# Transformer layer: layernorm, grouped attention, LoRA SwiGLU feed-forward, gated residual output

A Trainium2 kernel in raw Bass, and a series of changes to it. Each change is traced through the code, then its result is given.

The kernel runs in stages, each with its own `ExitStack` of buffers and semaphores and one program per engine. `project` normalises `x` and writes transposed hi and lo halves and the q, k and v scratch; `fold_weights` adds the LoRA product to the gate, up and down weights. `feed_forward` loops over chunks of 512 tokens with `Fori`: the tensor engine makes the gate, up and down products in PSUM, the scalar engine takes tanh, and the vector engine forms `gated`, `hid` and `yo`. `attention` runs rounds over three buffers, with row maxima of round `i + 1` computed beside the exponentials and context products of round `i`. Within a stage, order between engines comes from semaphore counts, some of which start with a credit given by a gpsimd `memset`.

## The inputs

The reference program's inputs, by name, type and shape:

~~~text
L0_attn_x: float32 [2, 1024, 512]
L0_attn_Wq: float32 [512, 512]
L0_attn_Wkv: float32 [512, 256]
L0_attn_Wo: float32 [512, 512]
L0_attn_bo: float32 [512]
L0_ffn_gate_w: float32 [1376, 512]
L0_ffn_up_w: float32 [1376, 512]
L0_ffn_down_w: float32 [512, 1376]
L0_ffn_gate_a: float32 [16, 512]
L0_ffn_gate_b: float32 [1376, 16]
L0_ffn_up_a: float32 [16, 512]
L0_ffn_up_b: float32 [1376, 16]
L0_ffn_down_a: float32 [16, 1376]
L0_ffn_down_b: float32 [512, 16]
~~~

## The kernel

This version passes the check below. Parts that the changes do not touch are left out, as marked.

~~~python
from contextlib import ExitStack
import concourse.bass as bass
from concourse import mybir
F32 = mybir.dt.float32
F32R = mybir.dt.float32r
ACT = mybir.ActivationFunctionType
ALU = mybir.AluOpType
AX = mybir.AxisListType
P = 128
LOWEST = -3.0e38
DMA = 16
class Pool:
    def __init__(self, nc, ctx, stage):
        self.nc, self.ctx, self.stage = nc, ctx, stage
    def sbuf(self, name, shape, dt=F32):
        return self.ctx.enter_context(self.nc.sbuf_tensor(f"{self.stage}_{name}", shape, dt))
    def psum(self, name):
        return self.ctx.enter_context(self.nc.psum_tensor(f"{self.stage}_{name}", [P, 512], F32))
    def sem(self, name):
        return self.ctx.enter_context(self.nc.semaphore(f"{self.stage}_{name}"))
def matmul_hi_lo(pe, out, lhs_hi, lhs_lo, rhs_hi, rhs_lo, start, stop):
    pe.matmul(out, lhs_hi, rhs_hi, start=start, stop=False)
    pe.matmul(out, lhs_hi, rhs_lo, start=False, stop=False)
    return pe.matmul(out, lhs_lo, rhs_hi, start=False, stop=stop)
def identity(pool_engine, tile, made):
    pool_engine.memset(tile[:, :], 0.0).then_inc(made, 1)
    pool_engine.wait_ge(made, 1)
    pool_engine.affine_select(out=tile[:, :], in_=tile[:, :], compare_op=ALU.not_equal, fill=1.0,
                              base=0, pattern=[[-1, P]], channel_multiplier=1).then_inc(made, 1)
def project(nc, x, Wq, Wkv, s, dims):
    TOK, D, H, G, HD, T = dims["TOK"], dims["D"], dims["H"], dims["G"], dims["HD"], dims["T"]
    C = 512
    NCH, KT, TT = TOK // C, D // P, C // P
    QB = H * HD // P
    NB = QB + 1
    with ExitStack() as ctx:
# ... lines 37 to 79 left out
        LN_STEPS = 8
        block = ctx.enter_context(nc.Block())
        @block.sync
        def _(sp):
            def load_x(c):
                if c >= 2:
                    sp.wait_ge(xn_ready, c - 1)
                sp.dma_start(x_in[:, c % 2], x_rows[c]).then_inc(x_landed[c % 2], DMA)
            load_x(0)
            sp.dma_start(wq[:, :, :], Wq.rearrange("(k p) n -> p k n", p=P)).then_inc(w_landed, DMA)
            sp.dma_start(wkv[:, :, :, :, :].rearrange("p k g a e -> p k (g a e)"),
                         Wkv.rearrange("(k p) n -> p k n", p=P)).then_inc(w_landed, DMA)
            load_x(1)
            for c in range(NCH):
                b, t0 = divmod(c * C, T)
                sp.wait_ge(xT_lo, KT * (c + 1))
                for src, dst in ((xTh, s["xT_hi"]), (xTl, s["xT_lo"])):
                    sp.dma_start(dst[c], src[:, c % 2].bitcast(F32)).then_inc(xT_stored[c % 2], DMA)
                for blk in range(NB):
                    n = NB * c + blk
                    sp.wait_ge(p_lo, n + 1)
                    hi = ph[:, n % 2].bitcast(F32)
                    lo = pl[:, n % 2].bitcast(F32)
                    if blk < QB:
                        dst = s["q"][b, blk * (P // HD):(blk + 1) * (P // HD), :, :, t0:t0 + C]
                        parts = (hi, hi, lo)
                    else:
                        dst = s["k"][:, b, :, :, t0:t0 + C]
                        parts = (hi, lo, hi)
                    for j, part in enumerate(parts):
                        sp.dma_start(dst[:, j], part).then_inc(p_stored[n % 2], DMA)
                sp.wait_ge(v_copied, c + 1)
                sp.dma_start(s["v"][:, b].rearrange("g p t e -> p g t e")[:, :, t0 // P:t0 // P + TT],
                             vs[:, c % 2]).then_inc(v_stored[c % 2], DMA)
                if c + 2 < NCH:
                    load_x(c + 2)
            for i in range(2):
                sp.wait_ge(xT_stored[i], 2 * DMA * NCH // 2)
                sp.wait_ge(p_stored[i], 3 * DMA * NB * NCH // 2)
                sp.wait_ge(v_stored[i], DMA * NCH // 2)
        @block.gpsimd
        def _(pool):
            identity(pool, ident, id_made)
        @block.vector
        def _(dve):
            def layernorm(c):
                base = LN_STEPS * c
                sl = c % 2
                def step(k, ins):
                    ins.then_inc(ln, 1)
                    dve.wait_ge(ln, base + k + 1)
# ... lines 131 to 137 left out
                ve, std, y, a, r = (small[:, k] for k in range(5))
                step(2, dve.tensor_scalar(ve, mv[:, :, 1], 1e-5, None, ALU.add))
                dve.wait_ge(std_ready, c + 1)
                step(3, dve.reciprocal(y, std))
                step(4, dve.tensor_tensor(a, y, y, ALU.mult))
                step(5, dve.tensor_tensor(r, a, ve, ALU.mult))
                step(6, dve.tensor_scalar(a, r, -0.5, 1.5, ALU.mult, ALU.add))
                step(7, dve.tensor_tensor(r, y, a, ALU.mult))
                if c >= 2:
# ... lines 147 to 154 left out
            dve.tensor_tensor(wkl[:, :, :, :], wkv[:, :, :, 0], wkh[:, :, :, :], ALU.subtract).then_inc(w_lo, 1)
            for c in range(NCH):
                for k in range(KT):
                    n = KT * c + k
                    dve.wait_ge(xT_hi, n + 1)
                    dve.tensor_tensor(xTl[:, c % 2, k], xT[:, c % 2, k], xTh[:, c % 2, k],
                                      ALU.subtract).then_inc(xT_lo, 1)
                if c + 1 < NCH:
                    layernorm(c + 1)
                for blk in range(NB):
# ... lines 165 to 168 left out
        def _(act):
            def root(c):
                act.wait_ge(ln, LN_STEPS * c + 3)
                nc.scalar.activation(small[:, 1], small[:, 0], ACT.Sqrt).then_inc(std_ready, 1)
            root(0)
            act.wait_ge(w_landed, 2 * DMA)
            nc.scalar.activation(wqh[:, :, :], wq[:, :, :], ACT.Copy)
            nc.scalar.activation(wv[:, :, :, :], wkv[:, :, :, 1], ACT.Copy)
            nc.scalar.activation(wkh[:, :, :, :], wkv[:, :, :, 0], ACT.Copy).then_inc(w_hi, 1)
            for c in range(NCH):
                if c >= 2:
                    act.wait_ge(v_done, c - 1)
                    act.wait_ge(xT_stored[c % 2], 2 * DMA * (c // 2))
                for k in range(KT):
                    n = KT * c + k
                    act.wait_ge(turned, n + 1)
                    nc.scalar.activation(xT[:, c % 2, k], tb[n % 2][:, :], ACT.Copy)
                    nc.scalar.activation(xTh[:, c % 2, k], tb[n % 2][:, :], ACT.Copy).then_inc(xT_hi, 1)
                if c + 1 < NCH:
                    root(c + 1)
                for blk in range(NB):
                    n = NB * c + blk
                    act.wait_ge(p_done, n + 1)
                    act.wait_ge(p_stored[n % 2], 3 * DMA * (n // 2))
                    nc.scalar.activation(ph[:, n % 2], pb[n % 4][:, :], ACT.Copy).then_inc(p_hi, 1)
                act.wait_ge(v_done, c + 1)
                act.wait_ge(v_stored[c % 2], DMA * (c // 2))
                nc.scalar.activation(vs[:, c % 2].rearrange("p g t e -> p t g e"),
                                     vb[c % 2][:, :].rearrange("p (t g e) -> p t g e", t=TT, g=G),
                                     ACT.Copy).then_inc(v_copied, 1)
        @block.tensor
        def _(pe):
# ... lines 201 to 212 left out
            pe.wait_ge(w_lo, 2)
            for c in range(NCH):
                sl = c % 2
                pe.wait_ge(xT_lo, KT * (c + 1))
# ... lines 217 to 234 left out
                mm.then_inc(v_done, 1)
                if c + 1 < NCH:
                    turn(c + 1)
def fold_weights(nc, w, lora, out, dims):
    D, F, R = dims["D"], dims["F"], dims["R"]
    KT = D // P
    NH = -(-F // P)
    rows = [min(P, F - P * h) for h in range(NH)]
    FULL = F // P
    with ExitStack() as ctx:
# ... lines 245 to 267 left out
        NGU = 2 * NH
        N = NGU + NH
# ... lines 270 to 273 left out
        def _(sp):
            for i, n in enumerate(("gate", "up")):
                sp.dma_start(a_gu[:, i], lora[n + "_a"]).then_inc(small_landed, DMA)
                b = lora[n + "_b"]
                sp.dma_start(b_gu[:, i, 0:FULL], b[0:FULL * P].rearrange("(h p) r -> p h r", p=P))\
                    .then_inc(small_landed, DMA)
                sp.dma_start(b_gu[0:rows[-1], i, FULL], b[FULL * P:F]).then_inc(small_landed, DMA)
            sp.dma_start(a_d[:, :], lora["down_a"]).then_inc(small_landed, DMA)
            sp.dma_start(b_d[:, :, :], lora["down_b"].rearrange("(k p) r -> p k r", p=P)).then_inc(small_landed, DMA)
            for n in range(N):
                if n >= 3:
                    sp.wait_ge(eff_done if n - 3 < NGU else turned, n - 2)
                h = n % NH
                hp = rows[h]
                if n < NGU:
                    sp.dma_start(raw[0:hp, n % 3], w["gate" if n < NH else "up"][h * P:h * P + hp])\
                        .then_inc(raw_landed[n % 3], DMA)
                else:
                    sp.dma_start(raw[:, n % 3].rearrange("p (k h) -> p k h", k=KT)[:, :, 0:hp],
                                 w["down"].rearrange("(k p) h -> p k h", p=P)[:, :, h * P:h * P + hp])\
                        .then_inc(raw_landed[n % 3], DMA)
        @block.gpsimd
        def _(pool):
            identity(pool, ident, id_made)
        @block.tensor
        def _(pe):
# ... lines 300 to 348 left out
        def _(act):
            act.wait_ge(b_turned, 1)
            for i in range(2):
                for q in range(3):
                    w_ = min(512, F - 512 * q)
                    nc.scalar.activation(bT_gu[:, i, 512 * q:512 * q + w_], bank[3 * i + q][0:R, 0:w_],
                                         ACT.Copy).then_inc(b_copied, 1)
            nc.scalar.activation(bT_d[:, :], bank[6][0:R, :], ACT.Copy).then_inc(b_copied, 1)
            for n in range(NGU):
                h = n % NH
                hp = rows[h]
                act.wait_ge(turned, n + 1)
                dst = out["gate_hi" if n < NH else "up_hi"]
                nc.scalar.activation(dst[:, :, h * P:h * P + hp],
                                     bank[2 + n % 2][:, :].rearrange("p (k h) -> p k h", k=KT)[:, :, 0:hp],
                                     ACT.Copy).then_inc(hi_done, 1)
            for n in range(NGU, N):
                h = n % NH
                hp = rows[h]
                act.wait_ge(turned, n + 1)
                if n >= NGU + 2:
                    act.wait_ge(eff_done, n - 1)
                nc.scalar.activation(turned_sb[0:hp, n % 2], bank[4 + n % 2][0:hp, :], ACT.Copy).then_inc(copied, 1)
                act.wait_ge(eff_done, n + 1)
                nc.scalar.activation(out["down_hi"][0:hp, h], eff[0:hp, n % 2], ACT.Copy).then_inc(hi_done, 1)
        @block.vector
        def _(dve):
            def effective(n):
                h = n % NH
                hp = rows[h]
                dve.wait_ge(lora_done, n + 1)
                if n < NGU:
                    dve.wait_ge(raw_landed[n % 3], DMA * (n // 3 + 1))
                    if n >= 2:
                        dve.wait_ge(turned, n - 1)
                    dve.tensor_tensor(eff[0:hp, n % 2], bank[n % 2][0:hp, :], raw[0:hp, n % 3], ALU.add)\
                        .then_inc(eff_done, 1)
                else:
                    dve.wait_ge(copied, n - NGU + 1)
                    dve.wait_ge(turned, n - 1)
                    dve.tensor_tensor(eff[0:hp, n % 2], bank[n % 2][0:hp, :], turned_sb[0:hp, n % 2], ALU.add)\
                        .then_inc(eff_done, 1)
            def low(n):
                h = n % NH
                hp = rows[h]
                dve.wait_ge(hi_done, n + 1)
                if n < NGU:
                    k = "gate" if n < NH else "up"
                    dve.tensor_tensor(out[k + "_lo"][:, :, h * P:h * P + hp],
                                      bank[2 + n % 2][:, :].rearrange("p (k h) -> p k h", k=KT)[:, :, 0:hp],
                                      out[k + "_hi"][:, :, h * P:h * P + hp], ALU.subtract).then_inc(lo_done, 1)
                else:
                    dve.tensor_tensor(out["down_lo"][0:hp, h], eff[0:hp, n % 2], out["down_hi"][0:hp, h],
                                      ALU.subtract).then_inc(lo_done, 1)
            for n in range(NGU + 1):
                if n < NGU:
                    effective(n)
                if n >= 1:
                    low(n - 1)
            for n in range(NGU, N):
                effective(n)
                low(n)
def feed_forward(nc, w, s, dims):
    TOK, D, F = dims["TOK"], dims["D"], dims["F"]
    C = 512
    NCH, KT, TT = TOK // C, D // P, C // P
    NH = -(-F // P)
    rows = [min(P, F - P * h) for h in range(NH)]
    with ExitStack() as ctx:
        m = Pool(nc, ctx, "ffn")
        xh = m.sbuf("x_hi", [P, KT, C], F32R)
        xl = m.sbuf("x_lo", [P, KT, C], F32R)
        th = m.sbuf("tanh", [P, 2, C])
        gated = m.sbuf("gated", [P, C])
        hid = m.sbuf("hid", [P, 2, C])
        hh = m.sbuf("hid_hi", [P, 2, C], F32R)
        hl = m.sbuf("hid_lo", [P, 2, C], F32R)
        yt = m.sbuf("y_tanh", [P, 2, D])
        yo = m.sbuf("y_out", [P, 2, D])
        gb = [m.psum(f"gate{i}") for i in range(2)]
        ub = [m.psum(f"up{i}") for i in range(2)]
        acc = [m.psum(f"acc{i}") for i in range(TT)]
        x_landed = m.sem("x_landed")
        g_done = m.sem("g_done")
        u_done = m.sem("u_done")
        th_done = m.sem("th_done")
        gated_done = m.sem("gated_done")
        hid_done = m.sem("hid_done")
        hh_done = m.sem("hh_done")
        hl_done = m.sem("hl_done")
        down_done = m.sem("down_done")
        yt_done = m.sem("yt_done")
        yo_done = m.sem("yo_done")
        y_stored = [m.sem(f"y_stored{i}") for i in range(2)]
        start = m.sem("start")
        g_dst = s["g"].rearrange("(c t p) d -> c t p d", p=P, t=TT)
        block = ctx.enter_context(nc.Block())
        @block.gpsimd
        def _(pool):
            pool.memset(th[:, 0, 0:2], 0.0).then_inc(gated_done, 2)
            pool.memset(th[:, 1, 0:2], 0.0).then_inc(hid_done, 2)
            pool.memset(th[:, 1, 2:4], 0.0).then_inc(down_done, 2)
            pool.memset(th[:, 0, 2:4], 0.0).then_inc(start, 1)
        @block.sync
        def _(sp):
            with sp.Fori(0, NCH) as c:
                sp.wait_ge(u_done, NH * c)
                sp.dma_start(xh[:, :, :].bitcast(F32), s["xT_hi"][bass.ds(c, 1)].rearrange("o p k n -> (o p) k n"))\
                    .then_inc(x_landed, DMA)
                sp.dma_start(xl[:, :, :].bitcast(F32), s["xT_lo"][bass.ds(c, 1)].rearrange("o p k n -> (o p) k n"))\
                    .then_inc(x_landed, DMA)
                for t in range(TT):
                    sp.wait_ge(yo_done, TT * c + (t + 1))
                    sp.dma_start(g_dst[bass.ds(c, 1), t].rearrange("o p d -> (o p) d"), yo[:, t % 2])\
                        .then_inc(y_stored[t % 2], DMA)
            for i in range(2):
                sp.wait_ge(y_stored[i], DMA * NCH * TT // 2)
        @block.tensor
        def _(pe):
            def down(c, h):
                hp = rows[h]
                pe.wait_ge(hl_done, NH * c + (h + 1))
                if h == 0:
                    pe.wait_ge(yo_done, TT * c)
                for t in range(TT):
                    lh, ll = (v[0:hp, h % 2, t * P:(t + 1) * P] for v in (hh, hl))
                    mm = matmul_hi_lo(pe, acc[t][:, :], lh, ll, w["down_hi"][0:hp, h], w["down_lo"][0:hp, h],
                                      h == 0, h == NH - 1)
                mm.then_inc(down_done, 1)
            with pe.Fori(0, NCH) as c:
                pe.wait_ge(x_landed, 2 * DMA * (c + 1))
                for h in range(NH):
                    hp = rows[h]
                    back = 0 if h == 0 else 1
                    for bank, kind, free, done in ((gb, "gate", gated_done, g_done), (ub, "up", hid_done, u_done)):
                        pe.wait_ge(free, NH * c + (h + 2 - back))
                        for k in range(KT):
                            wh, wl = (w[kind + p_][:, k, h * P:h * P + hp] for p_ in ("_hi", "_lo"))
                            mm = matmul_hi_lo(pe, bank[h % 2][0:hp, :], wh, wl, xh[:, k], xl[:, k],
                                              k == 0, k == KT - 1)
                        mm.then_inc(done, 1)
                    if h >= 1:
                        down(c, h - 1)
                down(c, NH - 1)
        @block.scalar
        def _(act):
            act.wait_ge(start, 1)
            with act.Fori(0, NCH) as c:
                for h in range(NH):
                    hp = rows[h]
                    act.wait_ge(g_done, NH * c + (h + 1))
                    nc.scalar.activation(th[0:hp, h % 2], gb[h % 2][0:hp, :], ACT.Tanh, scale=0.5)\
                        .then_inc(th_done, 1)
                    act.wait_ge(hid_done, NH * c + (h + 3))
                    act.wait_ge(down_done, NH * c + (h + 2 if h == 0 else h + 1))
                    nc.scalar.activation(hh[0:hp, h % 2], hid[0:hp, h % 2], ACT.Copy).then_inc(hh_done, 1)
                act.wait_ge(down_done, NH * c + (NH + 2))
                for t in range(TT):
                    if t >= 2:
                        act.wait_ge(yo_done, TT * c + (t - 1))
                    nc.scalar.activation(yt[:, t % 2], acc[t][:, :], ACT.Tanh, scale=0.5).then_inc(yt_done, 1)
        @block.vector
        def _(dve):
            with dve.Fori(0, NCH) as c:
                for h in range(NH):
                    hp = rows[h]
                    dve.wait_ge(th_done, NH * c + (h + 1))
                    dve.scalar_tensor_tensor(out=gated[0:hp], in0=th[0:hp, h % 2], scalar=1.0, in1=gb[h % 2][0:hp, :],
                                             op0=ALU.add, op1=ALU.mult).then_inc(gated_done, 1)
                    dve.wait_ge(gated_done, NH * c + (h + 3))
                    dve.wait_ge(u_done, NH * c + (h + 1))
                    dve.scalar_tensor_tensor(out=hid[0:hp, h % 2], in0=gated[0:hp], scalar=0.5, in1=ub[h % 2][0:hp, :],
                                             op0=ALU.mult, op1=ALU.mult).then_inc(hid_done, 1)
                    dve.wait_ge(hh_done, NH * c + (h + 1))
                    dve.tensor_tensor(hl[0:hp, h % 2], hid[0:hp, h % 2], hh[0:hp, h % 2], ALU.subtract)\
                        .then_inc(hl_done, 1)
                for t in range(TT):
                    dve.wait_ge(yt_done, TT * c + (t + 1))
                    dve.wait_ge(y_stored[t % 2], (TT // 2) * DMA * c + DMA * (t // 2))
                    dve.scalar_tensor_tensor(out=yo[:, t % 2], in0=yt[:, t % 2], scalar=1.0, in1=acc[t][:, :],
                                             op0=ALU.add, op1=ALU.mult).then_inc(yo_done, 1)
JOBS = [
    [(0, 0, 512, 0, 0), (3, 384, 512, 896, 128), (1, 128, 512, 512, 0)],
    [(0, 512, 1024, 0, 0), (1, 512, 1024, 512, 0)],
    [(2, 512, 1024, 0, 0), (3, 512, 1024, 512, 0)],
    [(4, 512, 1024, 0, 0), (7, 896, 1024, 896, 128), (5, 640, 1024, 512, 0)],
    [(2, 256, 512, 0, 0), (6, 768, 1024, 256, 0)],
]
JOB_COLS = [1024, 1024, 1024, 1024, 512]
DIAGONAL = [[0, 512, 896], [], [], [0, 512, 896], [0, 256]]
UNITS = [
    (0, 0, 256, 0, 0, True), (1, 0, 256, 128, 0, True), (2, 0, 384, 256, 0, True), (3, 0, 512, 384, 0, True),
    (4, 0, 512, 512, 0, False), (4, 512, 256, 0, 1, True),
    (5, 0, 512, 512, 0, False), (5, 512, 256, 128, 1, True),
    (6, 0, 512, 512, 0, False), (6, 512, 384, 256, 1, True),
    (7, 0, 512, 512, 0, False), (7, 512, 512, 384, 1, True),
]
def attention(nc, s, dims):
    B, G, HD, REP, T = dims["B"], dims["G"], dims["HD"], dims["REP"], dims["T"]
    N = B * G
    QT = T // P
    ROWS = 3 * HD
    AUG = ROWS + 2
    NBUF = 3
    NJ = len(JOBS)
    SLOTS = NJ * REP
    NU = len(UNITS) * REP
    MASKED = [j for j in range(NJ) if DIAGONAL[j]]
    LOADS = REP + 2 + 1
    with ExitStack() as ctx:
        m = Pool(nc, ctx, "att")
        q = m.sbuf("q", [P, NBUF, 2, T], F32R)
        k = m.sbuf("k", [P, NBUF, T], F32R)
        v = m.sbuf("v", [P, NBUF, QT, 2, HD])
        prob = m.sbuf("prob", [P, 3, REP, 1024])
        o_sb = m.sbuf("o_sb", [P, NBUF, T])
        ident = m.sbuf("ident", [P, P])
        tri = m.sbuf("tri", [P, P])
        takes_wait = m.sbuf("takes_wait", [P, NJ])
        dve_wait = m.sbuf("dve_wait", [P, 2])
        credit = m.sbuf("credit", [P, 8])
        junk = m.sbuf("junk", [P, 2, P])
        part = m.sbuf("part_max", [P, REP, QT, 3])
        neg = m.sbuf("neg_max", [P, REP, QT])
        neg_pad = m.sbuf("neg_pad", [P, P])
        neg_parts = neg_pad[:, 0:REP * 2 * QT].rearrange("p (h a t) -> p h a t", h=REP, a=2)
        neg_rows = m.sbuf("neg_rows", [REP * 2 * QT, P])
        sb_ = [m.psum(f"s{i}") for i in range(2)]
        st = [ctx.enter_context(nc.psum_tensor(f"att_st{i}", [P, 1024], F32)) for i in range(2)]
        ob = [m.psum(f"o{i}") for i in range(2)]
        id_made = m.sem("id_made")
        tri_made = m.sem("tri_made")
        const = m.sem("const")
        loaded = [m.sem(f"loaded{i}") for i in range(NBUF)]
        s_done = m.sem("s_done")
        s_read = m.sem("s_read")
        m_step = m.sem("m_step")
        m_split = m.sem("m_split")
        m_turned = m.sem("m_turned")
        m_copied = m.sem("m_copied")
        m_landed = m.sem("m_landed")
        st_done = m.sem("st_done")
        exp_done = m.sem("exp_done")
        masked = m.sem("masked")
        pv_done = m.sem("pv_done")
        o_copied = m.sem("o_copied")
        o_stored = [m.sem(f"o_stored{i}") for i in range(NBUF)]
        q_dram = s["q"].rearrange("b h j e t -> (b h) (j e) t")
        k_dram = s["k"].rearrange("g b j e t -> (g b) (j e) t")
        v_dram = s["v"].rearrange("g b p t e -> (g b) p t e")
        block = ctx.enter_context(nc.Block())
        def head_rows(h, n):
            return slice(64 * (h % 2), 64 * (h % 2) + n)
        @block.gpsimd
        def _(pool):
            pool.memset(k[:, :, :].bitcast(F32), 1.0).then_inc(const, 1)
            pool.memset(v[:, :, :, :, :], 1.0).then_inc(const, 1)
            pool.memset(part[:, :, :, :], LOWEST).then_inc(const, 1)
            pool.memset(neg_pad[:, :], 0.0).then_inc(const, 1)
            pool.memset(tri[:, :], 0.0).then_inc(tri_made, 1)
            pool.wait_ge(tri_made, 1)
            pool.affine_select(out=tri[:, :], in_=tri[:, :], compare_op=ALU.is_ge, fill=LOWEST,
                               base=0, pattern=[[-1, P]], channel_multiplier=1).then_inc(tri_made, 1)
            identity(pool, ident, id_made)
            pool.memset(credit[:, 0:2], 0.0).then_inc(s_read, 2)
            pool.memset(credit[:, 2:4], 0.0).then_inc(exp_done, 2)
            pool.memset(credit[:, 4:6], 0.0).then_inc(pv_done, 3)
            pool.memset(credit[:, 6:8], 0.0).then_inc(const, 1)
            def mask(t, u):
                i = NBUF * t + u
                for j in MASKED:
                    slot = (NJ * u + j) % 3
                    pool.wait_ge(exp_done, SLOTS * i + (REP * (j + 1) + 2))
                    pool.tensor_tensor(takes_wait[:, j:j + 1], tri[:, 0:1], tri[:, 0:1], ALU.add)
                    for col in DIAGONAL[j]:
                        blk = prob[:, slot, :, col:col + P]
                        ins = pool.affine_select(out=blk, in_=blk, compare_op=ALU.is_ge, fill=0.0, base=0,
                                                 pattern=[[0, REP], [1, P]], channel_multiplier=-1)
                    ins.then_inc(masked, 1)
            with pool.Fori(0, N // NBUF) as t:
                for u in range(NBUF):
                    mask(t, u)
            mask(N // NBUF, 0)
        @block.sync
        def _(sp):
            def load(i, u):
                for h in range(REP):
                    sp.dma_start(q[head_rows(h, ROWS), u, h // 2].bitcast(F32),
                                 q_dram[bass.ds(REP * i + h, 1)].rearrange("o r t -> (o r) t"))\
                        .then_inc(loaded[u], DMA)
                for h in range(2):
                    sp.dma_start(k[head_rows(h, ROWS), u].bitcast(F32),
                                 k_dram[bass.ds(i, 1)].rearrange("o r t -> (o r) t")).then_inc(loaded[u], DMA)
                sp.dma_start(v[:, u, :, 0], v_dram[bass.ds(i, 1)].rearrange("o p t e -> (o p) t e"))\
                    .then_inc(loaded[u], DMA)
            def put_max(i, u):
                sp.wait_ge(m_copied, i + 1)
                for h in range(REP):
                    r0 = 64 * (h % 2) + ROWS
                    sp.dma_start(q[r0:r0 + 2, u, h // 2].bitcast(F32).rearrange("r (a n) -> r a n", n=P),
                                 neg_rows[2 * QT * h:2 * QT * (h + 1), :]).then_inc(m_landed, DMA)
            def store(i, u, t):
                sp.wait_ge(o_copied, i + 1)
                sp.dma_start(s["o"][bass.ds(i, 1)].rearrange("o p t -> (o p) t"), o_sb[:, u])\
                    .then_inc(o_stored[u], DMA)
            sp.wait_ge(const, 5)
            load(0, 0)
            load(1, 1)
            put_max(0, 0)
            def round_(t, u, more=True):
                i = NBUF * t + u
                if more:
                    sp.wait_ge(pv_done, NJ * i + 3)
                    load(i + 2, (u + 2) % NBUF)
                put_max(i + 1, (u + 1) % NBUF)
                store(i, u, t)
            with sp.Fori(0, N // NBUF - 1) as t:
                for u in range(NBUF):
                    round_(t, u)
            t = N // NBUF - 1
            for u in range(NBUF):
                round_(t, u, more=NBUF * t + u + 2 < N)
            store(N - 1, 0, N // NBUF)
            for u in range(NBUF):
                sp.wait_ge(o_stored[u], DMA * (N // NBUF + (u == 0)))
        @block.tensor
        def _(pe):
            def score_unit(i, t, u, w):
                pair, rest = divmod(w, 2 * len(UNITS))
                spec, odd = divmod(rest, 2)
                h = 2 * pair + odd
                qt, k0, wd, *_ = UNITS[spec]
                if w == 0:
                    pe.wait_ge(loaded[u], LOADS * DMA * (t + 1))
                    pe.wait_ge(m_copied, i)
                pe.wait_ge(s_read, NU * i + (w + 1))
                r = head_rows(h, ROWS)
                pe.matmul(sb_[w % 2][:, 0:wd], q[r, u, h // 2, qt * P:(qt + 1) * P], k[r, u, k0:k0 + wd],
                          start=True, stop=True).then_inc(s_done, 1)
            def turn_max(i):
                pe.wait_ge(m_split, i + 1)
                pe.transpose(sb_[0][:, 0:P], neg_pad[:, :], ident[:, :]).then_inc(m_turned, 1)
            def scores_t(i, u, j, h):
                n = REP * j + h
                pe.wait_ge(exp_done, SLOTS * i + (n + 1))
                r = head_rows(h, AUG)
                for kt, q0, q1, col, more in JOBS[j]:
                    mm = pe.matmul(st[n % 2][:, col - more:col + q1 - q0], k[r, u, kt * P:(kt + 1) * P],
                                   q[r, u, h // 2, q0 - more:q1], start=True, stop=True)
                mm.then_inc(st_done, 1)
            def context(i, u, j):
                slot = (NJ * u + j) % 3
                if DIAGONAL[j]:
                    pe.wait_ge(masked, len(MASKED) * i + (MASKED.index(j) + 1))
                else:
                    pe.wait_ge(exp_done, SLOTS * i + (REP * (j + 1) + 2))
                if j == 0:
                    pe.wait_ge(o_copied, i)
                for kt, q0, q1, col, _ in JOBS[j]:
                    for h in range(REP):
                        c, a = divmod(q0, 512)
                        mm = pe.matmul(ob[c][32 * h:32 * h + 2 * HD, a:a + q1 - q0],
                                       v[:, u, kt].rearrange("p a e -> p (a e)"),
                                       prob[:, slot, h, col:col + q1 - q0],
                                       start=kt == 0, stop=j == NJ - 1)
                mm.then_inc(pv_done, 1)
            def round_(t, u, more=True):
                i = NBUF * t + u
                nt, nu = (t, u + 1) if u + 1 < NBUF else (t + 1, 0)
                pe.wait_ge(m_landed, REP * DMA * (i + 1))
                w = 0
                for j in range(NJ):
                    for h in range(REP):
                        if more:
                            for _ in range(3):
                                if w < NU:
                                    score_unit(i + 1, nt, nu, w)
                                    w += 1
                        scores_t(i, u, j, h)
                    if j >= 1:
                        context(i, u, j - 1)
                if more:
                    turn_max(i + 1)
                context(i, u, NJ - 1)
            pe.wait_ge(id_made, 2)
            for w in range(NU):
                score_unit(0, 0, 0, w)
            turn_max(0)
            with pe.Fori(0, N // NBUF) as t:
                for u in range(NBUF):
                    round_(t, u)
            round_(N // NBUF, 0, more=False)
        @block.scalar
        def _(act):
            def copy_max(i):
                act.wait_ge(m_turned, i + 1)
                act.wait_ge(m_landed, REP * DMA * i)
                nc.scalar.activation(neg_rows[:, :], sb_[0][0:REP * 2 * QT, 0:P], ACT.Copy).then_inc(m_copied, 1)
            def round_(t, u, more=True):
                i = NBUF * t + u
                for j in range(NJ):
                    slot = (NJ * u + j) % 3
                    act.wait_ge(pv_done, NJ * i + (j + 1))
                    for h in range(REP):
                        n = REP * j + h
                        act.wait_ge(st_done, SLOTS * i + (n + 1))
                        nc.scalar.activation(prob[:, slot, h, 0:JOB_COLS[j]], st[n % 2][:, 0:JOB_COLS[j]], ACT.Exp,
                                             scale=float(HD) ** -0.5).then_inc(exp_done, 1)
                if more:
                    copy_max(i + 1)
                act.wait_ge(pv_done, NJ * i + (NJ + 3))
                act.wait_ge(o_stored[u], DMA * t)
                nc.scalar.activation(o_sb[:, u, 0:512], ob[0][:, :], ACT.Copy)
                nc.scalar.activation(o_sb[:, u, 512:1024], ob[1][:, :], ACT.Copy).then_inc(o_copied, 1)
            copy_max(0)
            with act.Fori(0, N // NBUF) as t:
                for u in range(NBUF):
                    round_(t, u)
            round_(N // NBUF, 0, more=False)
        @block.vector
        def _(dve):
            def maxima(i):
                for w in range(NU):
                    pair, rest = divmod(w, 2 * len(UNITS))
                    spec, odd = divmod(rest, 2)
                    h = 2 * pair + odd
                    qt, k0, wd, off, dst, diag = UNITS[spec]
                    dve.wait_ge(s_done, NU * i + (w + 1))
                    if off:
                        ins = dve.tensor_reduce(part[:, h, qt, dst:dst + 1], sb_[w % 2][:, 0:off], AX.X, ALU.max)
                    else:
                        dve.tensor_copy(dve_wait[:, w % 2:w % 2 + 1], tri[:, 0:1])
                    if diag:
                        ins = dve.tensor_tensor_reduce(junk[:, w % 2], sb_[w % 2][:, off:off + P], tri[:, :], 1.0,
                                                       LOWEST, ALU.add, ALU.max, part[:, h, qt, 2:3])
                    ins.then_inc(s_read, 1)
                dve.wait_ge(s_read, NU * i + (NU + 2))
                dve.tensor_reduce(neg[:, :, :], part[:, :, :, :], AX.X, ALU.max, negate=True).then_inc(m_step, 1)
                dve.wait_ge(m_step, 2 * i + 1)
                dve.wait_ge(m_turned, i)
                dve.tensor_copy(neg_parts[:, :, 0].bitcast(F32R), neg[:, :, :]).then_inc(m_step, 1)
                dve.wait_ge(m_step, 2 * i + 2)
                dve.tensor_tensor(neg_parts[:, :, 1].bitcast(F32R), neg[:, :, :], neg_parts[:, :, 0],
                                  ALU.subtract).then_inc(m_split, 1)
            dve.wait_ge(const, 5)
            dve.wait_ge(tri_made, 2)
            maxima(0)
            with dve.Fori(1, N) as i:
                maxima(i)
def combine(nc, x, Wo, bo, out, s, dims):
    TOK, D, B, G, REP, HD, T = (dims[n] for n in ("TOK", "D", "B", "G", "REP", "HD", "T"))
    C = 512
    NCH, KT, TT = TOK // C, D // P, C // P
    N = B * G
    GP = P // (REP * HD)
    with ExitStack() as ctx:
        m = Pool(nc, ctx, "cmb")
        sums = m.sbuf("sums", [P, 512])
        inv = m.sbuf("inv", [P, 512])
        wo = m.sbuf("wo", [P, KT, D])
        woh = m.sbuf("wo_hi", [P, KT, D], F32R)
# ... lines 810 to 843 left out
        def _(sp):
# ... lines 845 to 877 left out
            load(1)
            for c in range(NCH):
                for t in range(TT):
                    n = TT * c + t
                    sp.wait_ge(r_done, n + 1)
                    sp.dma_start(o_rows[n], r2[:, n % 2]).then_inc(stored[n % 2], DMA)
                if c + 2 < NCH:
                    load(c + 2)
            for i in range(2):
                sp.wait_ge(stored[i], DMA * NCH * TT // 2)
        @block.scalar
        def _(act):
            act.wait_ge(w_landed, 2 * DMA)
            nc.scalar.activation(woh[:, :, :], wo[:, :, :], ACT.Copy).then_inc(w_hi, 1)
            for c in range(NCH):
                for kb in range(KT):
                    act.wait_ge(cn_done, KT * c + kb + 1)
                    if c >= 2:
                        act.wait_ge(s_done, TT * (c - 1))
                    nc.scalar.activation(ch[:, c % 2, kb], cn[:, kb], ACT.Copy).then_inc(ch_done, 1)
        @block.vector
        def _(dve):
            dve.wait_ge(sums_landed, N * DMA)
            dve.reciprocal(inv[:, :], sums[:, :]).then_inc(inv_done, 1)
            dve.wait_ge(w_hi, 1)
            dve.tensor_tensor(wol[:, :, :], wo[:, :, :], woh[:, :, :], ALU.subtract).then_inc(w_lo, 1)
            def normalise(c):
                sl = c % 2
                dve.wait_ge(c_landed[sl], (GP + GP * REP) * KT * DMA * (c // 2 + 1))
                if c >= 1:
                    dve.wait_ge(cl_done, KT * c)
                for kb in range(KT):
                    dve.tensor_tensor(cn[:, kb], cr[:, sl, kb], rr[:, sl, kb], ALU.mult).then_inc(cn_done, 1)
                for kb in range(KT):
                    n = KT * c + kb
                    dve.wait_ge(ch_done, n + 1)
                    dve.tensor_tensor(cl[:, sl, kb], cn[:, kb], ch[:, sl, kb], ALU.subtract).then_inc(cl_done, 1)
            normalise(0)
            for c in range(NCH):
                if c + 1 < NCH:
                    normalise(c + 1)
                dve.wait_ge(t_landed[c % 2], 2 * DMA * (c // 2 + 1))
                for t in range(TT):
                    n = TT * c + t
                    dve.wait_ge(s_done, n + 1)
                    dve.tensor_tensor(r1[:, n % 2], bank[n % 4][:, :], bias[:, :], ALU.add).then_inc(r_step, 1)
                    dve.wait_ge(r_step, 2 * n + 1)
                    dve.wait_ge(stored[n % 2], DMA * (n // 2))
                    dve.scalar_tensor_tensor(out=r2[:, n % 2], in0=r1[:, n % 2], scalar=0.5, in1=gs[:, c % 2, t],
                                             op0=ALU.mult, op1=ALU.mult).then_inc(r_step, 1)
                    dve.wait_ge(r_step, 2 * n + 2)
                    dve.tensor_tensor(r2[:, n % 2], r2[:, n % 2], xs[:, c % 2, t], ALU.add).then_inc(r_done, 1)
        @block.tensor
        def _(pe):
            pe.wait_ge(w_lo, 1)
            for c in range(NCH):
                pe.wait_ge(cl_done, KT * (c + 1))
                for t in range(TT):
                    n = TT * c + t
                    if n >= 4:
                        pe.wait_ge(r_done, n - 3)
                    for kb in range(KT):
                        lh, ll = (a[:, c % 2, kb, t * P:(t + 1) * P] for a in (ch, cl))
                        mm = matmul_hi_lo(pe, bank[n % 4][:, :], lh, ll, woh[:, kb], wol[:, kb],
                                          kb == 0, kb == KT - 1)
                    mm.then_inc(s_done, 1)
def layer(nc, x, Wq, Wkv, Wo, bo, gate_w, up_w, down_w, gate_a, gate_b, up_a, up_b, down_a, down_b, out):
    B, T, D = x.shape
    F, R = gate_b.shape
    H, G = 32, 8
    HD = D // H
    dims = dict(B=B, T=T, TOK=B * T, D=D, F=F, R=R, H=H, G=G, HD=HD, REP=H // G)
    TOK, KT, NH = B * T, D // P, -(-F // P)
# ... lines 951 to 955 left out
    s = {n: nc.dram_tensor(f"scratch_{n}", shape, F32).ap() for n, shape in scratch.items()}
# ... lines 957 to 966 left out
_INS = ['x', 'Wq', 'Wkv', 'Wo', 'bo']
_INS = [f"L0_attn_{n}" for n in _INS] + [f"L0_ffn_{n}" for n in (
    'gate_w', 'up_w', 'down_w', 'gate_a', 'gate_b', 'up_a', 'up_b', 'down_a', 'down_b')]
def kernel(**inputs):
# ... lines 971 to 975 left out
    for name in _INS:
        a = np.ascontiguousarray(inputs[name])
        arrays[f"in_{name}"] = a
        args.append(nc.dram_tensor(f"in_{name}", a.shape, mybir.dt.from_np(a.dtype), kind="ExternalInput").ap())
    shape = inputs["L0_attn_x"].shape
    args.append(nc.dram_tensor("out", shape, F32, kind="ExternalOutput").ap())
# ... lines 982 to 985 left out
~~~

## The check

Each version is built for the chip and then run in the instruction-level simulator with its race detector on. The run must end, and the outputs must be finite and agree with the reference within bounds. A version can fail by a data race (a PSUM bank conflict among them), a semaphore race, a deadlock, NaN or inf, wrong values, a read of memory that it has not written, or a refusal by the build. The simulator fills memory that was never written with NaN and refuses most reads of bytes that still belong to an earlier tile.

## Change 1, to the kernel above

~~~diff
--- before.py
+++ after.py
@@ -448,28 +448,32 @@
             pool.memset(th[:, 0, 0:2], 0.0).then_inc(gated_done, 2)
             pool.memset(th[:, 1, 0:2], 0.0).then_inc(hid_done, 2)
             pool.memset(th[:, 1, 2:4], 0.0).then_inc(down_done, 2)
-            pool.memset(th[:, 0, 2:4], 0.0).then_inc(start, 1)
+            pool.memset(th[:, 0, 2:4], 0.0).then_inc(u_done, 1)
+            pool.memset(th[:, 0, 4:6], 0.0).then_inc(yo_done, 1)
+            for i in range(2):
+                pool.memset(th[:, 1, 4 + 2 * i:6 + 2 * i], 0.0).then_inc(y_stored[i], 1)
+            pool.memset(th[:, 0, 6:8], 0.0).then_inc(start, 1)
         @block.sync
         def _(sp):
             with sp.Fori(0, NCH) as c:
-                sp.wait_ge(u_done, NH * c)
+                sp.wait_ge(u_done, NH * c + 1)
                 sp.dma_start(xh[:, :, :].bitcast(F32), s["xT_hi"][bass.ds(c, 1)].rearrange("o p k n -> (o p) k n"))\
                     .then_inc(x_landed, DMA)
                 sp.dma_start(xl[:, :, :].bitcast(F32), s["xT_lo"][bass.ds(c, 1)].rearrange("o p k n -> (o p) k n"))\
                     .then_inc(x_landed, DMA)
                 for t in range(TT):
-                    sp.wait_ge(yo_done, TT * c + (t + 1))
+                    sp.wait_ge(yo_done, TT * c + (t + 2))
                     sp.dma_start(g_dst[bass.ds(c, 1), t].rearrange("o p d -> (o p) d"), yo[:, t % 2])\
                         .then_inc(y_stored[t % 2], DMA)
             for i in range(2):
-                sp.wait_ge(y_stored[i], DMA * NCH * TT // 2)
+                sp.wait_ge(y_stored[i], DMA * NCH * TT // 2 + 1)
         @block.tensor
         def _(pe):
             def down(c, h):
                 hp = rows[h]
                 pe.wait_ge(hl_done, NH * c + (h + 1))
                 if h == 0:
-                    pe.wait_ge(yo_done, TT * c)
+                    pe.wait_ge(yo_done, TT * c + 1)
                 for t in range(TT):
                     lh, ll = (v[0:hp, h % 2, t * P:(t + 1) * P] for v in (hh, hl))
                     mm = matmul_hi_lo(pe, acc[t][:, :], lh, ll, w["down_hi"][0:hp, h], w["down_lo"][0:hp, h],
@@ -505,7 +509,7 @@
                 act.wait_ge(down_done, NH * c + (NH + 2))
                 for t in range(TT):
                     if t >= 2:
-                        act.wait_ge(yo_done, TT * c + (t - 1))
+                        act.wait_ge(yo_done, TT * c + t)
                     nc.scalar.activation(yt[:, t % 2], acc[t][:, :], ACT.Tanh, scale=0.5).then_inc(yt_done, 1)
         @block.vector
         def _(dve):
@@ -516,7 +520,7 @@
                     dve.scalar_tensor_tensor(out=gated[0:hp], in0=th[0:hp, h % 2], scalar=1.0, in1=gb[h % 2][0:hp, :],
                                              op0=ALU.add, op1=ALU.mult).then_inc(gated_done, 1)
                     dve.wait_ge(gated_done, NH * c + (h + 3))
-                    dve.wait_ge(u_done, NH * c + (h + 1))
+                    dve.wait_ge(u_done, NH * c + (h + 2))
                     dve.scalar_tensor_tensor(out=hid[0:hp, h % 2], in0=gated[0:hp], scalar=0.5, in1=ub[h % 2][0:hp, :],
                                              op0=ALU.mult, op1=ALU.mult).then_inc(hid_done, 1)
                     dve.wait_ge(hh_done, NH * c + (h + 1))
@@ -524,7 +528,7 @@
                         .then_inc(hl_done, 1)
                 for t in range(TT):
                     dve.wait_ge(yt_done, TT * c + (t + 1))
-                    dve.wait_ge(y_stored[t % 2], (TT // 2) * DMA * c + DMA * (t // 2))
+                    dve.wait_ge(y_stored[t % 2], (TT // 2) * DMA * c + (DMA * (t // 2) + 1))
                     dve.scalar_tensor_tensor(out=yo[:, t % 2], in0=yt[:, t % 2], scalar=1.0, in1=acc[t][:, :],
                                              op0=ALU.add, op1=ALU.mult).then_inc(yo_done, 1)
 JOBS = [
@@ -566,7 +570,7 @@
         tri = m.sbuf("tri", [P, P])
         takes_wait = m.sbuf("takes_wait", [P, NJ])
         dve_wait = m.sbuf("dve_wait", [P, 2])
-        credit = m.sbuf("credit", [P, 8])
+        credit = m.sbuf("credit", [P, 16])
         junk = m.sbuf("junk", [P, 2, P])
         part = m.sbuf("part_max", [P, REP, QT, 3])
         neg = m.sbuf("neg_max", [P, REP, QT])
@@ -613,7 +617,10 @@
             pool.memset(credit[:, 0:2], 0.0).then_inc(s_read, 2)
             pool.memset(credit[:, 2:4], 0.0).then_inc(exp_done, 2)
             pool.memset(credit[:, 4:6], 0.0).then_inc(pv_done, 3)
-            pool.memset(credit[:, 6:8], 0.0).then_inc(const, 1)
+            pool.memset(credit[:, 6:8], 0.0).then_inc(o_copied, 1)
+            for u in range(NBUF):
+                pool.memset(credit[:, 8 + u:9 + u], 0.0).then_inc(o_stored[u], 1)
+            pool.memset(credit[:, 12:13], 0.0).then_inc(const, 1)
             def mask(t, u):
                 i = NBUF * t + u
                 for j in MASKED:
@@ -648,7 +655,7 @@
                     sp.dma_start(q[r0:r0 + 2, u, h // 2].bitcast(F32).rearrange("r (a n) -> r a n", n=P),
                                  neg_rows[2 * QT * h:2 * QT * (h + 1), :]).then_inc(m_landed, DMA)
             def store(i, u, t):
-                sp.wait_ge(o_copied, i + 1)
+                sp.wait_ge(o_copied, i + 2)
                 sp.dma_start(s["o"][bass.ds(i, 1)].rearrange("o p t -> (o p) t"), o_sb[:, u])\
                     .then_inc(o_stored[u], DMA)
             sp.wait_ge(const, 5)
@@ -670,7 +677,7 @@
                 round_(t, u, more=NBUF * t + u + 2 < N)
             store(N - 1, 0, N // NBUF)
             for u in range(NBUF):
-                sp.wait_ge(o_stored[u], DMA * (N // NBUF + (u == 0)))
+                sp.wait_ge(o_stored[u], DMA * (N // NBUF + (u == 0)) + 1)
         @block.tensor
         def _(pe):
             def score_unit(i, t, u, w):
@@ -703,7 +710,7 @@
                 else:
                     pe.wait_ge(exp_done, SLOTS * i + (REP * (j + 1) + 2))
                 if j == 0:
-                    pe.wait_ge(o_copied, i)
+                    pe.wait_ge(o_copied, i + 1)
                 for kt, q0, q1, col, _ in JOBS[j]:
                     for h in range(REP):
                         c, a = divmod(q0, 512)
@@ -757,7 +764,7 @@
                 if more:
                     copy_max(i + 1)
                 act.wait_ge(pv_done, NJ * i + (NJ + 3))
-                act.wait_ge(o_stored[u], DMA * t)
+                act.wait_ge(o_stored[u], DMA * t + 1)
                 nc.scalar.activation(o_sb[:, u, 0:512], ob[0][:, :], ACT.Copy)
                 nc.scalar.activation(o_sb[:, u, 512:1024], ob[1][:, :], ACT.Copy).then_inc(o_copied, 1)
             copy_max(0)
~~~

This change starts `u_done`, `yo_done`, `y_stored`, `o_copied` and `o_stored` with a credit of one from a gpsimd `memset` and raises the waits on them by one. Two things are to be checked: whether every wait on these semaphores rises by exactly its credit, and whether each credit is ordered before the first other increment of its semaphore.

In `feed_forward`, `u_done` has two waits (sync, vector), `yo_done` three (sync, `down`, scalar) and `y_stored` two (vector, the final sync loop). In `attention`, `o_copied` has two (`store`, `context`) and `o_stored` two (`round_`, the final loop). All eleven stand in the diff, each one higher, against one `memset` adding 1 per semaphore. For `hid` at step `h` the count is 1 + NH * c + (h + 1), exactly `NH * c + (h + 2)`, so `ub` is read after its product.

The first product on `u_done` needs `x_landed`, whose loads sit behind `u_done` >= 1. `down(c, 0)` in chunk 0 waits for `yo_done` >= 1 before any `yo`. The vector engine waits for `y_stored[t % 2]` >= 1 before the first write of each half, so before its store. Round 0's `context` waits for `o_copied` >= 1, while the scalar engine raises it only at `pv_done` >= 8, after five contexts. It also waits for `o_stored[u]` >= 1 before the `o_copied` that `store` needs. The new memsets use separate columns; those on `th` stand before the one on `start`, which the scalar engine awaits before its first tanh, and `const` still receives five increments.

Verdict: it passes the check.

Result: the version passed the check.

## Change 2, to the kernel above

~~~diff
--- before.py
+++ after.py
@@ -703,7 +703,7 @@
                 else:
                     pe.wait_ge(exp_done, SLOTS * i + (REP * (j + 1) + 2))
                 if j == 0:
-                    pe.wait_ge(o_copied, i)
+                    pe.wait_ge(o_copied, i + 1)
                 for kt, q0, q1, col, _ in JOBS[j]:
                     for h in range(REP):
                         c, a = divmod(q0, 512)
@@ -757,7 +757,7 @@
                 if more:
                     copy_max(i + 1)
                 act.wait_ge(pv_done, NJ * i + (NJ + 3))
-                act.wait_ge(o_stored[u], DMA * t)
+                act.wait_ge(o_stored[u], DMA * t + 1)
                 nc.scalar.activation(o_sb[:, u, 0:512], ob[0][:, :], ACT.Copy)
                 nc.scalar.activation(o_sb[:, u, 512:1024], ob[1][:, :], ACT.Copy).then_inc(o_copied, 1)
             copy_max(0)
~~~

This change raises by one the tensor engine's wait on `o_copied` in `context` and the scalar engine's wait on `o_stored[u]` in `round_` of `attention`. Two things are to be checked: whether `o_copied` can reach `i + 1` before `context` runs job 0 of round `i`, and whether `o_stored[u]` can reach `DMA * t + 1` before `o_sb[:, u]` is written in that round.

`o_copied` has no credit and one source: the second activation into `o_sb`, at the end of the scalar `round_`. After `i` rounds it stands at `i`, while `context` with `j == 0` now asks for `i + 1`. In round 0 the tensor engine issues the `scores_t` of jobs 0 and 1, which brings `st_done` to 8, then enters `context` for job 0. `masked` reaches 1 there, but `pe.wait_ge(o_copied, i + 1)` asks for 1 and finds 0.

The scalar engine exponentiates those two jobs, passes `pv_done` >= 3 on the credit, and waits for `st_done` >= 9. That needs the first score of job 2, which follows the stuck `context` in the tensor engine's order. So the scalar engine never reaches the `o_sb` copies, and `o_copied` stays at 0. The circle is closed.

Before round `i`, `o_stored[u]` holds `DMA * t`. The store that would raise it waits for `o_copied` >= `i + 1`, which the scalar engine gives only after this wait. At `t` = 0 it asks for 1 against 0, a second circle, but the scalar engine stops before reaching it.

Verdict: it deadlocks.

Result: the version deadlocked.

~~~text
DeadlockException: Deadlock detected!
simulate(): machine quiescent with 48 timeline(s) still parked — deadlock:
  core 0 I-2450: parked on SemWait { wait: SyncWait { sync_type: semaphore, id: 164, ant_name: Some("att_exp_done"), wait_mode: sem_ge_reg, wait_value: None, wait_reg: Some("Pool_tmp_2447") }, receive_overhead_ns: 35 }
  core 0 I-2451: parked on DeviceAcquire { device: Engine { engine: Pool, component: WAIT_STAGE }, role: OTHER, parts: DeviceParts { mask: 65535, mode: 0 } }
  core 0 I-2452: parked on DeviceAcquire { device: Engine { engine: Pool, component: WAIT_STAGE }, role: OTHER, parts: DeviceParts { mask: 65535, mode: 0 } }
  core 0 I-2453: parked on DeviceAcquire { device: Engine { engine: Pool, component: WAIT_STAGE }, role: OTHER, parts: DeviceParts { mask: 65535, mode: 0 } }
[cut]
~~~

## Change 3, to the kernel above

~~~diff
--- before.py
+++ after.py
@@ -516,7 +516,7 @@
                     dve.scalar_tensor_tensor(out=gated[0:hp], in0=th[0:hp, h % 2], scalar=1.0, in1=gb[h % 2][0:hp, :],
                                              op0=ALU.add, op1=ALU.mult).then_inc(gated_done, 1)
                     dve.wait_ge(gated_done, NH * c + (h + 3))
-                    dve.wait_ge(u_done, NH * c + (h + 1))
+                    dve.wait_ge(u_done, NH * c + (h + 2))
                     dve.scalar_tensor_tensor(out=hid[0:hp, h % 2], in0=gated[0:hp], scalar=0.5, in1=ub[h % 2][0:hp, :],
                                              op0=ALU.mult, op1=ALU.mult).then_inc(hid_done, 1)
                     dve.wait_ge(hh_done, NH * c + (h + 1))
~~~

This change raises by one the vector engine's wait on `u_done` before it computes `hid` in `feed_forward`. Two things are to be checked: whether the tensor engine can finish the next `up` product while `hid` for step `h` is still pending, and whether `u_done` can reach `NH * c + (h + 2)` at the last `h` of a chunk.

`u_done` starts at 0 and rises once per `up` product. The tensor engine runs gate and up for `h`, then `down(c, h - 1)`. Up for `h + 1` waits for `hid_done` >= NH * c + (h + 2), which with the credit of 2 needs only `h` earlier `hid` writes in the chunk, and `ub` has two banks. The `down(c, h - 1)` before it needs `hl` of step `h - 1`, which the vector engine has already made. So for `h` < NH - 1 the next product does finish while `hid` for `h` is pending.

At `h` = NH - 1 in chunk 0 the wait asks for NH + 1, but the chunk has only NH up products. Product NH + 1 is the first of chunk 1. Before it stands `down(c, NH - 1)`, which waits for `hl_done` >= NH. That `hl` follows `hh`, for which the scalar engine waits on `hid_done` >= NH + 2, and that `hid` is what the vector engine is holding back. Vector waits for tensor, tensor for `hl`, and `hl` for the same vector step, so no engine moves. The sync engine stays at its first `yo_done` wait.

Verdict: it deadlocks.

Result: the version deadlocked.

~~~text
DeadlockException: Deadlock detected!
simulate(): machine quiescent with 31 timeline(s) still parked — deadlock:
  core 0 I-1649: parked on SemWait { wait: SyncWait { sync_type: semaphore, id: 146, ant_name: Some("ffn_yo_done"), wait_mode: sem_ge_reg, wait_value: None, wait_reg: Some("SP_tmp_1646") }, receive_overhead_ns: 0 }
  core 0 I-2134: parked on DeviceAcquire { device: Engine { engine: PE, component: WAIT_STAGE }, role: OTHER, parts: DeviceParts { mask: 65535, mode: 0 } }
  core 0 I-2134: parked on SemWait { wait: SyncWait { sync_type: semaphore, id: 143, ant_name: Some("ffn_hl_done"), wait_mode: sem_ge_reg, wait_value: None, wait_reg: Some("PE_tmp_2092") }, receive_overhead_ns: 29 }
  core 0 I-2135: parked on DeviceAcquire { device: Engine { engine: PE, component: WAIT_STAGE }, role: OTHER, parts: DeviceParts { mask: 65535, mode: 0 } }
[cut]
~~~

## Change 4, on top of change 1

~~~diff
--- before.py
+++ after.py
@@ -456,13 +456,13 @@
         @block.sync
         def _(sp):
             with sp.Fori(0, NCH) as c:
-                sp.wait_ge(u_done, NH * c + 1)
+                sp.wait_ge(u_done, NH * c)
                 sp.dma_start(xh[:, :, :].bitcast(F32), s["xT_hi"][bass.ds(c, 1)].rearrange("o p k n -> (o p) k n"))\
                     .then_inc(x_landed, DMA)
                 sp.dma_start(xl[:, :, :].bitcast(F32), s["xT_lo"][bass.ds(c, 1)].rearrange("o p k n -> (o p) k n"))\
                     .then_inc(x_landed, DMA)
                 for t in range(TT):
-                    sp.wait_ge(yo_done, TT * c + (t + 2))
+                    sp.wait_ge(yo_done, TT * c + (t + 1))
                     sp.dma_start(g_dst[bass.ds(c, 1), t].rearrange("o p d -> (o p) d"), yo[:, t % 2])\
                         .then_inc(y_stored[t % 2], DMA)
             for i in range(2):
~~~

This change lowers by one the sync engine's waits on `u_done` before the loads of `xh` and `xl` and on `yo_done` before each store of `yo`. Two things are to be checked: whether each store starts only after its half of `yo` has been written, and whether each load starts only after the previous chunk's matmuls have finished reading `xh` and `xl`.

`yo_done` carries a credit of 1 and rises by one with each `scalar_tensor_tensor` into `yo`. Store `t` of chunk 0 now waits for `t + 1`, which is the credit plus `t` writes, while its own half is write number `t + 1`. At `t` = 0 the credit alone satisfies the wait. The sync engine gets there straight after issuing the two loads. The first write of `yo[:, 0]` stands behind `yt_done`, and so behind every `down` of the chunk. The store therefore reads `yo[:, 0]` before any line has written it, while its bytes can still belong to a buffer of an earlier stage, and the simulator refuses such a read. On a chip, leftover bytes would go to `s["g"]`.

For `c` >= 1 the load's wait `NH * c` is met by the credit and one product too few. Yet the sync engine reaches it only after the last store of the chunk before, which waited for three real `yo` writes of that chunk. Those follow `down_done` at NH * (c - 1) + NH + 2, so after its last `down`. The skill's TensorE page says that MATMULs complete in program order, so the reads of `xh` and `xl` are over. The loads hold; the first store does not.

Verdict: it reads memory that it has not written, or goes out of bounds.

Result: the version read memory that it had not written, or went out of bounds.

~~~text
RuntimeError: Attempt to read data for sbuf tensor ffn_y_out (id: 49) accessed memory that's potentially conflicting with
  - wts_bT_d (line 16, 
~~~

## Change 5, on top of change 1

~~~diff
--- before.py
+++ after.py
@@ -466,7 +466,7 @@
                     sp.dma_start(g_dst[bass.ds(c, 1), t].rearrange("o p d -> (o p) d"), yo[:, t % 2])\
                         .then_inc(y_stored[t % 2], DMA)
             for i in range(2):
-                sp.wait_ge(y_stored[i], DMA * NCH * TT // 2 + 1)
+                sp.wait_ge(y_stored[i], DMA * NCH * TT // 2)
         @block.tensor
         def _(pe):
             def down(c, h):
~~~

This change lowers by one the sync engine's final waits on `y_stored[i]` in `feed_forward`, leaving the credit of one in place. Two things are to be checked: whether each final wait can pass only after the last store counted by `y_stored[i]` has landed, and whether every later read of `s["g"]` and reuse of `yo` comes after those stores.

`TT` is 4, so `y_stored[0]` counts the stores `t` = 0 and 2 and `y_stored[1]` those of `t` = 1 and 3: 32 per chunk, 32 * NCH in all, and 32 * NCH + 1 with the credit. The final wait now asks for 32 * NCH. Before the last store on `y_stored[0]`, which is `t` = 2 of the last chunk, the count is 1 + 32 * NCH - 16, or 32 * NCH - 15. Fifteen more are enough. The Trainium skill's DMA page says that a DMA's 16 comes as single increments from engines that finish independently, and that only the full 16 means all data landed. The wait can thus pass part-way through that store, with one engine's share outstanding. `i` = 1 has the same gap with `t` = 3.

Inside the loop the vector engine waits for 32 * c + 16 * (t // 2) + 1, the exact count, so reuse of `yo` there is ordered. Its highest value, 32 * NCH - 15, excludes the last store on each semaphore. Only the final waits cover those two stores, and behind them `feed_forward` gives up `yo` and hands on `s["g"]`.

Verdict: it fails with a semaphore race.

Result: the version failed with a semaphore race.

~~~text
SemaphoreRace: SP (I-1683) waits for semaphore $147 ffn_y_stored0 >= 128, which can be met part-way through SP (I-1671) (incremented it to 129): on hardware the wait may pass before all of it has landed.
~~~
